# A change to a kernel

A Trainium2 kernel in Tile. Each change is traced through the code before it is run; then its result is given, and at the end why.

## The inputs

From the reference program:

~~~python
kernel_name = 'mk_sandwich_d1_jaxref_r8_e9f66d'
~~~

The reference program's inputs, by name, type and shape:

~~~text
L0_attn_x: float32 [1, 2048, 256]
L0_attn_wq_codes: float32 [256, 2048]
L0_attn_wq_scales: float32 [8, 2048]
L0_attn_bq: float32 [2048]
L0_attn_wk_codes: float32 [256, 2048]
L0_attn_wk_scales: float32 [8, 2048]
L0_attn_bk: float32 [2048]
L0_attn_wv_codes: float32 [256, 2048]
L0_attn_wv_scales: float32 [8, 2048]
L0_attn_bv: float32 [2048]
L0_attn_wo_codes: float32 [2048, 256]
L0_attn_wo_scales: float32 [64, 256]
L0_attn_bo: float32 [256]
L0_ffn_Wr: float32 [256, 8]
L0_ffn_Wg: float32 [8, 256, 176]
L0_ffn_Wu: float32 [8, 256, 176]
L0_ffn_Wd: float32 [8, 176, 256]
~~~

## The kernel

This version passes the check below.

~~~python
from contextlib import ExitStack
import concourse.bass as bass
import concourse.tile as tile
from concourse import bass_isa, mybir
from concourse.masks import make_identity
from concourse._compat import with_exitstack
F32 = mybir.dt.float32
F32R = mybir.dt.float32r
BF = mybir.dt.bfloat16
HP = mybir.dt.float16
I32 = mybir.dt.int32
U32 = mybir.dt.uint32
AF = mybir.ActivationFunctionType
ALU = mybir.AluOpType
AX = mybir.AxisListType
PSUM = bass.MemoryType.PSUM
DRAM = bass.MemoryType.DRAM
S = 2048
D = 256
NH = 16
F = NH * 128
NT = S // 128
E = 8
I = 176
EI = E * I
NCH = EI // 128
EPS = 1e-5
ISQ = 1.0 / 128.0 ** 0.5
XS = 1024.0
PS = 16384.0
POOL_COLS = 512
@with_exitstack
def sandwich(
    ctx: ExitStack,
    tc: tile.TileContext,
    x: bass.AP,
    wq_codes: bass.AP,
    wq_scales: bass.AP,
    bq: bass.AP,
    wk_codes: bass.AP,
    wk_scales: bass.AP,
    bk: bass.AP,
    wv_codes: bass.AP,
    wv_scales: bass.AP,
    bv: bass.AP,
    wo_codes: bass.AP,
    wo_scales: bass.AP,
    bo: bass.AP,
    wr: bass.AP,
    wg: bass.AP,
    wu: bass.AP,
    wd: bass.AP,
    sel: bass.AP,
    sel8: bass.AP,
    out: bass.AP,
):
    nc = tc.nc
    const = ctx.enter_context(tc.tile_pool(name="const", bufs=1))
    dram = ctx.enter_context(tc.tile_pool(name="dram", bufs=1, space=DRAM))
    ot_d = [dram.tile([128, NH, 2, 512], HP, name=f"ot_d{b}") for b in range(4)]
    nhalf = const.tile([128, 4], F32)
    nc.gpsimd.memset(nhalf, -0.5)
    bqT = const.tile([128, NH], F32)
    bkT = const.tile([128, NH], F32)
    sig = const.tile([128, 4], F32)
    def rstd_of(mv, n, pool):
        v = pool.tile([128, n], F32, name="ln_v")
        nc.vector.tensor_scalar(v, mv[:, :, 1], EPS, None, ALU.add)
        r = pool.tile([128, n], F32, name="ln_r")
        nc.gpsimd.tensor_tensor(r, v, nhalf[:, :n], ALU.pow)
        return r
    manual = ctx.enter_context(tc.manual_schedule())
    ident = const.tile([128, 128], F32)
    ident_h = const.tile([128, 128], HP)
    iota8 = const.tile([128, 8], F32)
    one3 = const.tile([3, 128], F32)
    bvT = const.tile([128, NH], F32)
    bv3 = const.tile([128, NH, 3], BF)
    crow = const.tile([128, D], F32)
    rst = const.tile([128, 2, E], F32)
    rw = const.tile([128, 2, 2, E], F32R)
    res = const.tile([128, 2, NH], F32)
    def tail_consts(i):
        if i == 0:
            nc.sync.dma_start(out=bvT, in_=bv.rearrange("(h p) -> p h", p=128))
            nc.sync.dma_start(out=crow, in_=bo.partition_broadcast(128))
            nc.sync.dma_start(out=rst, in_=wr.rearrange("(kc p) e -> p kc e", p=128))
            make_identity(nc, ident)
            nc.gpsimd.iota(iota8, [[1, 8]], base=0, channel_multiplier=0,
                           allow_small_or_imprecise_dtypes=True)
            nc.gpsimd.memset(one3, 1.0)
        else:
            nc.gpsimd.tensor_copy(ident_h, ident)
            nc.gpsimd.tensor_copy(bv3[:, :, 0], bvT)
            nc.gpsimd.tensor_tensor(res[:, 0], bvT, bv3[:, :, 0], ALU.subtract)
            nc.gpsimd.tensor_copy(bv3[:, :, 1], res[:, 0])
            nc.gpsimd.tensor_tensor(res[:, 1], res[:, 0], bv3[:, :, 1], ALU.subtract)
            nc.gpsimd.tensor_copy(bv3[:, :, 2], res[:, 1])
            nc.gpsimd.tensor_copy(rw[:, 0], rst)
            nc.gpsimd.tensor_tensor(rw[:, 1], rst, rw[:, 0].bitcast(F32), ALU.subtract)
    small = ctx.enter_context(tc.tile_pool(name="small", bufs=4))
    proj_ctx = ExitStack()
    xpool = proj_ctx.enter_context(tc.tile_pool(name="xT", bufs=1, side="right"))
    xnT = xpool.tile([128, NT, 4, 128], HP)
    wpool = proj_ctx.enter_context(tc.tile_pool(name="w", bufs=2, side="right"))
    stage = proj_ctx.enter_context(tc.tile_pool(name="stage", bufs=1, side="right"))
    W = {}
    raw = {}
    def load_w(p, which, pool, eng, sbufs=1):
        codes, scales = {
            "q": (wq_codes, wq_scales),
            "k": (wk_codes, wk_scales),
            "v": (wv_codes, wv_scales),
        }[which]
        cols = bass.ts(p, 256)
        sc = pool.tile([128, 2, 256], F32, name="st_s", bufs=sbufs)
        sv = scales.rearrange("(kc b) n -> b kc n", b=4)
        for b in range(4):
            eng.dma_start(
                out=sc[32 * b : 32 * b + 32],
                in_=sv[b : b + 1, :, cols].to_broadcast([32, 2, 256]),
            )
        cd = pool.tile([128, 2, 256], F32, name="st_c", bufs=sbufs)
        eng.dma_start(
            out=cd, in_=codes.rearrange("(kc p) n -> p kc n", p=128)[:, :, cols]
        )
        raw[(p, which)] = (sc, cd)
    def scale_s(which):
        f = sig[:, 1:2] if which == "v" else 1.0 / XS
        ps, sc, cd = raw[(0, which)]
        nc.scalar.activation(sc, ps, AF.Copy, scale=f)
        raw[(0, which)] = (sc, cd)
    def dequant(p, which):
        sc, cd = raw.pop((p, which))
        f = sig[:, 1:2] if which == "v" else 1.0 / XS
        if p > 0:
            nc.gpsimd.tensor_scalar(sc, sc, f, 1.0, ALU.mult, ALU.mult)
        w = wpool.tile([128, 2, 256], BF, name="w" + which)
        nc.gpsimd.tensor_tensor(w, cd, sc, ALU.mult)
        W[(p, which)] = w
    psS = ctx.enter_context(tc.tile_pool(name="psS", bufs=3, space=PSUM))
    psA = ctx.enter_context(tc.tile_pool(name="psA", bufs=1, space=PSUM))
    kqv = ctx.enter_context(tc.tile_pool(name="kqv", bufs=2))
    soft_ctx, pt_ctx = ExitStack(), ExitStack()
    K = {}
    Q = {}
    V = {}
    pending = []
    def flush():
        while pending:
            pending.pop(0)()
    def proj_psum(tag):
        if tag == "s":
            return psS.tile([128, 2, 512], F32, name="pjs", tag="s", bufs=3)[:, 0]
        return psA.tile([128, 512], F32, name="pj", tag=tag)
    def proj_qk(which, h, b, tag="pj"):
        w = W[(h // 2, which)]
        bias = (bqT if which == "q" else bkT)[:, h : h + 1]
        ps = proj_psum(tag)
        col = bass.ts(h % 2, 128)
        n = 0
        for kc in range(2):
            for hl in range(2):
                nc.tensor.matmul(
                    ps, w[:, kc, col], xnT[:, 4 * b : 4 * b + 4, hl * 2 + kc, :],
                    start=(n == 0), stop=(n == 3),
                )
                n += 1
        t = kqv.tile([128, 2, 512], F32R, name=which + "T", bufs=8 if which == "k" else 2)
        nc.scalar.activation(t[:, 0, :], ps, AF.Identity, bias=bias)
        pending.append(lambda: nc.vector.scalar_tensor_tensor(
            t[:, 1, :], ps, bias, t[:, 0, :].bitcast(F32), ALU.add, ALU.subtract
        ))
        (Q if which == "q" else K)[(h, b)] = t
    def proj_v(p, t0, n, tag="pj"):
        w = W[(p, "v")]
        ps = proj_psum(tag)
        for j in range(n):
            i = 0
            for kc in range(2):
                for hl in range(2):
                    nc.tensor.matmul(
                        ps[:, bass.ts(j, 256)], xnT[:, t0 + j, hl * 2 + kc, :],
                        w[:, kc, :], start=(i == 0), stop=(i == 3),
                    )
                    i += 1
        if t0 % 4 == 0:
            V[(p, t0 // 4)] = kqv.tile([128, 2, 4, 256], HP, name="v", bufs=7)
        v = V[(p, t0 // 4)]
        sl = slice(t0 % 4, t0 % 4 + n)
        psv = ps[:, : n * 256].rearrange("p (t d) -> p t d", d=256)
        nc.scalar.copy(v[:, 0, sl, :], psv)
        pending.append(lambda: nc.vector.tensor_tensor(
            v[:, 1, sl, :], psv, v[:, 0, sl, :], ALU.subtract
        ))
    with tc.tile_pool(name="start", bufs=4) as st:
        xv = x.rearrange("b (c t p) d -> p (b c) t d", p=128, t=4)
        xts = [st.tile([128, 4, D], F32, name="xt") for c in range(4)]
        s8 = st.tile([8, 2, 128], F32, bufs=1)
        smax = st.tile([128, 128], F32, bufs=1)
        sc8 = st.tile([8, 3, 256], F32, bufs=1)
        nc.scalar.dma_start(out=s8, in_=sel8)
        for c in range(4):
            nc.sync.dma_start(out=xts[c], in_=xv[:, c])
        cds = {}
        for i, (which, codes, scales) in enumerate(
            (("k", wk_codes, wk_scales), ("q", wq_codes, wq_scales), ("v", wv_codes, wv_scales))
        ):
            nc.gpsimd.dma_start(out=sc8[:, i], in_=scales[:, 0:256])
            cd = st.tile([128, 2, 256], F32, name="cd0", bufs=3)
            nc.sync.dma_start(
                out=cd, in_=codes.rearrange("(kc p) n -> p kc n", p=128)[:, :, 0:256]
            )
            cds[which] = (i, cd)
        nc.scalar.dma_start(
            out=smax, in_=wv_scales.rearrange("b (c n) -> (b c) n", n=128)
        )
        nc.sync.dma_start(out=bkT, in_=bk.rearrange("(h p) -> p h", p=128))
        nc.sync.dma_start(out=bqT, in_=bq.rearrange("(h p) -> p h", p=128))
        for which, (i, cd) in cds.items():
            ps = psS.tile([128, 2, 512], F32, name="scb", tag="s", bufs=3)
            for kc in range(2):
                nc.tensor.matmul(
                    ps[:, 0, bass.ts(kc, 256)], s8[:, kc], sc8[:, i], start=True, stop=True
                )
            sc = st.tile([128, 2, 256], F32, name="sc0", bufs=3)
            raw[(0, which)] = (ps[:, 0].rearrange("p (k n) -> p k n", k=2), sc, cd)
        sm = st.tile([128, 4], F32, bufs=1)
        mvs, rs, nbs, xns, xhls = {}, {}, {}, {}, {}
        def ln0_stats(c):
            mvs[c] = st.tile([128, 4, 2], F32, name="mv")
            bs = st.tile([128, 4, 6], F32, name="bs")
            for t in range(4):
                nc.vector.bn_stats(bs[:, t], xts[c][:, t, :])
            for t in range(4):
                nc.vector.bn_aggr(mvs[c][:, t, :], bs[:, t])
            v = st.tile([128, 4], F32, name="v0")
            nc.vector.tensor_scalar(
                v, mvs[c][:, :, 1], EPS, 1.0 / (XS * XS), ALU.add, ALU.mult
            )
            rs[c] = st.tile([128, 4], F32, name="r0")
            nc.gpsimd.tensor_tensor(rs[c], v, nhalf, ALU.pow)
        def ln0_nb(c):
            nbs[c] = st.tile([128, 4], F32, name="nb0")
            nc.vector.scalar_tensor_tensor(
                nbs[c], mvs[c][:, :, 0], -1.0, rs[c], ALU.mult, ALU.mult
            )
        def ln0_norm(c, on_act):
            xns[c] = st.tile([128, 4, D], F32, name="xn", bufs=4)
            for t in range(4):
                r = rs[c][:, t : t + 1]
                if on_act:
                    nc.scalar.activation(
                        xns[c][:, t, :], xts[c][:, t, :], AF.Identity,
                        bias=nbs[c][:, t : t + 1], scale=r,
                    )
                else:
                    nc.vector.tensor_scalar(
                        xns[c][:, t, :], xts[c][:, t, :], mvs[c][:, t, 0:1], r,
                        ALU.subtract, ALU.mult,
                    )
        def ln0_high(c, direct=False):
            xhls[c] = st.tile([128, 4, 2, D], HP, name="xhl", bufs=4)
            if not direct:
                nc.scalar.copy(xhls[c][:, :, 0, :], xns[c])
                return
            for t in range(4):
                nc.scalar.activation(
                    xhls[c][:, t, 0, :], xts[c][:, t, :], AF.Identity,
                    bias=nbs[c][:, t : t + 1], scale=rs[c][:, t : t + 1],
                )
        def ln0_low(c, eng):
            eng.tensor_tensor(
                xhls[c][:, :, 1, :], xns[c], xhls[c][:, :, 0, :], ALU.subtract
            )
            nc.sync.dma_start_transpose(
                out=xnT[:, 4 * c : 4 * c + 4].rearrange("p t j q -> p (t j) q"),
                in_=xhls[c].rearrange("p t l d -> p (t l d)"),
            )
        ln0_stats(0)
        ln0_stats(1)
        scale_s("k")
        scale_s("q")
        ln0_nb(0)
        ln0_norm(0, False)
        ln0_high(0, True)
        nc.vector.tensor_reduce(sm[:, 0:1], smax, AX.X, ALU.max)
        ln0_nb(1)
        nc.vector.tensor_scalar(sm[:, 1:2], sm[:, 0:1], 1e-30, None, ALU.max)
        nc.gpsimd.partition_all_reduce(
            sm[:, 2:3], sm[:, 1:2], 128, bass_isa.ReduceOp.max
        )
        ln0_norm(1, True)
        ln0_high(1)
        ln0_stats(2)
        dequant(0, "k")
        nc.vector.tensor_scalar(
            sm.bitcast(I32)[:, 3:4], sm.bitcast(I32)[:, 2:3], 0x7F800000, None,
            ALU.bitwise_and,
        )
        ln0_low(0, nc.vector)
        nc.vector.tensor_scalar(sig[:, 2:3], sm[:, 3:4], 0.125, None, ALU.mult)
        ln0_stats(3)
        dequant(0, "q")
        ln0_nb(2)
        ln0_high(2, True)
        nc.vector.reciprocal(sig[:, 0:1], sig[:, 2:3])
        ln0_low(1, nc.vector)
        nc.vector.tensor_scalar(sig[:, 1:2], sig[:, 0:1], 1.0 / XS, None, ALU.mult)
        ln0_nb(3)
        ln0_high(3, True)
        scale_s("v")
        ln0_norm(2, False)
        ln0_low(2, nc.vector)
        ln0_norm(3, False)
        ln0_low(3, nc.vector)
        dequant(0, "v")
        proj_qk("k", 0, 0, "s")
        proj_qk("q", 0, 0)
        flush()
        proj_qk("k", 0, 1, "s")
        flush()
        proj_v(0, 0, 2, "pv")
        proj_v(0, 2, 2)
        flush()
    pt = pt_ctx.enter_context(tc.tile_pool(name="pt", bufs=2, reuse_waits="tile"))
    soft = soft_ctx.enter_context(tc.tile_pool(name="soft", bufs=2, reuse_waits="tile"))
    PT = {}
    def scores_half(h, t, half, m):
        q = Q[(h, t // 4)]
        qc = bass.ts(t % 4, 128)
        s = psS.tile([128, 2, 512], F32, name="s")
        for j in range(2):
            k = K[(h, 2 * half + j)]
            nc.tensor.matmul(s[:, j, :], q[:, 0, qc], k[:, 0, :], start=True, stop=False)
            nc.tensor.matmul(s[:, j, :], q[:, 0, qc], k[:, 1, :], start=False, stop=False)
        for j in range(2):
            k = K[(h, 2 * half + j)]
            nc.tensor.matmul(s[:, j, :], q[:, 1, qc], k[:, 0, :], start=False, stop=True)
        nc.vector.tensor_reduce(
            m[:, half : half + 1], s.rearrange("p a b -> p (a b)"), AX.X, ALU.max
        )
        return s
    def negmax(m):
        nc.vector.tensor_scalar(
            m[:, 2:3], m[:, 0:1], m[:, 1:2], -ISQ, ALU.max, ALU.mult
        )
    def softmax(h, t, ss, m):
        p = soft.tile([128, S], F32, name="p")
        for half in range(2):
            nc.scalar.activation(
                p[:, bass.ts(half, 1024)], ss[half].rearrange("p a b -> p (a b)"),
                AF.Exp, bias=m[:, 2:3], scale=ISQ, accum_out=m[:, 3 + half : 4 + half],
            )
        return p
    def recip(m):
        nc.vector.tensor_scalar(
            m[:, 5:6], m[:, 3:4], m[:, 4:5], 1.0 / PS, ALU.add, ALU.mult
        )
        nc.vector.reciprocal(m[:, 6:7], m[:, 5:6])
    def high_part(h, t, m, p):
        ph = soft.tile([128, S], HP, name="ph", bufs=3)
        nc.scalar.activation(ph, p, AF.Copy, scale=m[:, 6:7])
        if t % 4 == 0:
            PT[(h, t // 4)] = pt.tile([128, 4, 32, 128], HP, name="pt")
        nc.sync.dma_start_transpose(
            out=PT[(h, t // 4)][:, t % 4, 0:16, :], in_=ph
        )
        return ph
    CV = S - POOL_COLS
    def low_part(h, t, m, p, ph):
        pl = soft.tile([128, S], HP, name="pl")
        nc.vector.scalar_tensor_tensor(
            pl[:, :CV], p[:, :CV], m[:, 6:7], ph[:, :CV], ALU.mult, ALU.subtract
        )
        if CV < S:
            pr = soft.tile([128, POOL_COLS], F32, name="pr", bufs=1)
            nc.gpsimd.tensor_scalar(pr, p[:, CV:], m[:, 6:7], 1.0, ALU.mult, ALU.mult)
            nc.gpsimd.tensor_tensor(pl[:, CV:], pr, ph[:, CV:], ALU.subtract)
        nc.sync.dma_start_transpose(
            out=PT[(h, t // 4)][:, t % 4, 16:32, :], in_=pl
        )
    pvps = {}
    def pv_part(h, b, c0, c1):
        d = PT[(h, b)]
        if c0 == 0:
            pvps[(h, b)] = psA.tile([128, 512], F32, name="pv")
        ps = pvps[(h, b)]
        dc = bass.ts(h % 2, 128)
        for c in range(c0, c1):
            v = V[(h // 2, c // 4)]
            vh, vl = v[:, 0, c % 4, dc], v[:, 1, c % 4, dc]
            nc.tensor.matmul(ps, vh, d[:, :, c, :], start=(c == 0), stop=False)
            nc.tensor.matmul(ps, vh, d[:, :, 16 + c, :], start=False, stop=False)
            nc.tensor.matmul(ps, vl, d[:, :, c, :], start=False, stop=(c == 15))
        if c1 == 16:
            if (h, b) == (NH - 1, 3):
                o = kqv.tile([128, 2, 512], HP, name="o_last", tag="v", bufs=7)
            else:
                o = soft.tile([128, 2, 512], HP, name="o", bufs=1)
            nc.scalar.activation(o[:, 0, :], ps, AF.Copy, scale=1.0 / PS)
            nc.vector.scalar_tensor_tensor(
                o[:, 1, :], ps, 1.0 / PS, o[:, 0, :], ALU.mult, ALU.subtract
            )
            nc.gpsimd.dma_start(out=ot_d[b][:, h], in_=o)
    QK = {0: ("q", 0, 1), 2: ("k", 1, 0), 4: ("q", 0, 2), 6: ("k", 1, 1),
          8: ("q", 0, 3), 10: ("k", 1, 2), 12: ("q", 1, 0), 14: ("k", 1, 3)}
    def fill(h, t):
        p = h // 2
        if h == 0 and t < 6:
            proj_v(0, 4 + 2 * t, 2, "pv")
        if t in QK:
            kind, dh, b = QK[t]
            if h + dh < NH:
                proj_qk(kind, h + dh, b)
        elif h % 2 == 0:
            if t in (3, 5) and h > 0:
                proj_v(p, 12 + (t - 3) // 2, 1)
            elif t == 7 and h > 0:
                proj_v(p, 14, 2)
            elif t >= 9 and p + 1 < NH // 2:
                proj_v(p + 1, (t - 9) // 2, 1)
        elif p + 1 < NH // 2:
            proj_v(p + 1, 4 + t // 2, 1)
    def pv_unit(u):
        n, e = divmod(u - PVLAG, 8)
        if 0 <= n < 4 * NH:
            pv_part(n // 4, n % 4, 2 * e, 2 * e + 2)
    wo = []
    so = wo_scales.rearrange("(h b) n -> b h n", b=4)
    co = wo_codes.rearrange("(h p) n -> p h n", p=128)
    wo_raw = {}
    def load_wo(j, pool, tags, bufs):
        hs = slice(2 * j, 2 * j + 2)
        sc = pool.tile([128, 2, D], F32, name="wos", tag=tags[0], bufs=bufs)
        for b in range(4):
            nc.scalar.dma_start(
                out=sc[32 * b : 32 * b + 32],
                in_=so[b : b + 1, hs].to_broadcast([32, 2, D]),
            )
        cd = pool.tile([128, 2, D], F32, name="woc", tag=tags[1], bufs=bufs)
        nc.sync.dma_start(out=cd, in_=co[:, hs])
        wo_raw[j] = (sc, cd)
    def dequant_wo(j):
        sc, cd = wo_raw.pop(j)
        if j % 4 == 0:
            wo.append(kqv.tile([128, 8, D], BF, name="wo", tag="v", bufs=7))
        hs = slice(2 * (j % 4), 2 * (j % 4) + 2)
        nc.gpsimd.tensor_tensor(wo[j // 4][:, hs], cd, sc, ALU.mult)
    def bias_row():
        pb = psA.tile([128, 512], F32, name="pb", tag="pj")
        for h in range(NH):
            nc.tensor.matmul(
                pb[:3, :D], bv3[:, h, :], wo[h // 8][:, h % 8, :],
                start=(h == 0), stop=(h == NH - 1),
            )
        b3 = small.tile([3, D], F32, name="b3", bufs=1)
        nc.scalar.copy(b3, pb[:3, :D])
        return b3
    def bias_row2(b3):
        pb2 = psA.tile([128, 512], F32, name="pb2", tag="pj")
        nc.tensor.matmul(pb2[:, :D], one3, b3, start=True, stop=True)
        nc.vector.tensor_tensor(crow, pb2[:, :D], crow, ALU.add)
    def split_piece(dst, stg, on_pool):
        nc.scalar.copy(dst[0], stg)
        eng = nc.gpsimd if on_pool else nc.vector
        eng.tensor_tensor(dst[1], stg, dst[0].bitcast(F32), ALU.subtract)
    gu_raw = {}
    def load_gu(src, i, pool, tag, bufs, eng=None):
        kc, eh = divmod(i, 2)
        stg = pool.tile([128, 4, I], F32, name="gu_raw", tag=tag, bufs=bufs)
        (eng or nc.sync).dma_start(
            out=stg,
            in_=src.rearrange("e (kc p) i -> kc p e i", p=128)[kc][:, 4 * eh : 4 * eh + 4],
        )
        return stg
    def split_gu(dst, i, stg, on_pool):
        kc, eh = divmod(i, 2)
        cs = slice(4 * I * eh, 4 * I * eh + 4 * I)
        split_piece(
            (dst[:, 0, kc, cs], dst[:, 1, kc, cs]),
            stg.rearrange("p e i -> p (e i)"), on_pool,
        )
    OIN = {}
    def load_oi(b, half, j, tag="kT"):
        oi = kqv.tile(
            [128, 4, 2, 256], HP, name="oi", tag=tag, bufs={"kT": 8, "v": 7, "qT": 2}[tag]
        )
        nc.sync.dma_start(
            out=oi, in_=ot_d[b][:, 4 * j : 4 * j + 4, :, bass.ts(half, 256)]
        )
        OIN[(b, half, j)] = oi
    PVLAG = 13
    NS = NH * NT
    prev = None
    gw = selt = None
    gst = {}
    WO_LOAD = (0, 2, 4, 6, 8)
    WG_LOAD = (7, 9, 10, 11)
    def late(t):
        nonlocal gw, selt
        if t in WO_LOAD:
            load_wo(3 + WO_LOAD.index(t), kqv, ("kT", "kT"), 8)
        if t - 1 in WO_LOAD:
            dequant_wo(3 + WO_LOAD.index(t - 1))
        if t == 13:
            bias_row2(gst.pop("b3"))
        if t == 12:
            gst["b3"] = bias_row()
        if t == 9:
            proj_ctx.close()
            rp = ctx.enter_context(tc.tile_pool(name="gw", bufs=1, side="right"))
            gw = rp.tile([128, 2, 2, EI], F32R)
            selt = rp.tile([16, EI], HP)
            nc.sync.dma_start(out=selt, in_=sel)
        if 10 <= t < 14:
            split_gu(gw, t - 10, gst.pop(t - 10), True)
        if t in WG_LOAD:
            i = WG_LOAD.index(t)
            gst[i] = load_gu(wg, i, kqv, "kT", 8)
        if t == 9:
            load_oi(0, 1, 0, "v")
        if 11 <= t < 15:
            load_oi(0, 0, t - 11)
        if t == 15:
            load_oi(0, 1, 1, "qT")
    X1 = {}
    XV = x.rearrange("b (c t p) d -> p (b c) t d", p=128, t=4)
    defer = False
    for g in range(NS + 2):
        h, t = divmod(g, NT)
        live = g < NS
        if live:
            if t in (0, 3, 6) and h % 2 == 0 and h + 2 < NH:
                load_w(h // 2 + 1, "vkq"[t // 3], stage, nc.sync)
            m = small.tile([128, 8], F32, name="m", bufs=6)
            s0 = scores_half(h, t, 0, m)
            if g == 0:
                proj_qk("k", 0, 2)
                proj_qk("k", 0, 3, "pv")
                flush()
        if g == NS:
            load_oi(0, 1, 2)
            load_oi(0, 1, 3)
        if prev is not None:
            recip(prev[2])
        flush()
        if defer:
            pv_unit(2 * g - 1)
            defer = False
        pv_unit(2 * g)
        if prev is not None:
            hl = high_part(*prev)
        if live:
            s1 = scores_half(h, t, 1, m)
            negmax(m)
            p = softmax(h, t, (s0, s1), m)
        first = live and (2 * g + 1 - PVLAG) % 8 == 0
        if not first:
            pv_unit(2 * g + 1)
        if prev is not None:
            low_part(*prev, hl)
        if live:
            fill(h, t)
        if first and h == NH - 1:
            defer = True
        elif first:
            pv_unit(2 * g + 1)
        if live:
            prev = (h, t, m, p)
        else:
            prev = None
        if h % 2 == 0 and t in (2, 5, 8) and h + 2 < NH:
            dequant(h // 2 + 1, "vkq"[t // 3])
        if h == 0 and t in (8, 9):
            tail_consts(t - 8)
        if h == NH - 2 and t in (7, 10, 13):
            load_wo((t - 7) // 3, stage, ("st_s", "st_c"), 1)
        if h == NH - 2 and t in (9, 12, 15):
            dequant_wo((t - 9) // 3)
        if h == NH - 1:
            late(t)
        if g == NS:
            X1[0] = kqv.tile([128, 4, D], F32, name="x1_0", tag="kT", bufs=8)
            nc.sync.dma_start(out=X1[0], in_=XV[:, 0])
    UEND = 2 * (NS + 2)
    AT, MV, XT, CT = {}, {}, {}, {}
    OPS = {}
    def aux_psum(shape, dtype, name, tag):
        if tag == "s":
            return psS.tile(shape, dtype, name=name + "_s", tag="s", bufs=3)
        return psA.tile(shape, dtype, name=name, tag=tag)
    def op_mm(b, half, js, tag="pj"):
        if js[0] == 0:
            if half == 0:
                AT[b] = kqv.tile([128, 4, D], F32, name="at", tag="qT", bufs=2)
                MV[b] = small.tile([128, 4, 2], F32, name="mv")
            OPS[(b, half)] = aux_psum([128, 2, D], F32, "op", tag)
        ps = OPS[(b, half)]
        for j in js:
            oi = OIN.pop((b, half, j))
            for t in range(2):
                for hh in range(4):
                    for hl in range(2):
                        nc.tensor.matmul(
                            ps[:, t], oi[:, hh, hl, bass.ts(t, 128)],
                            wo[j // 2][:, 4 * (j % 2) + hh, :],
                            start=(j == 0 and t == 0 and hh == 0 and hl == 0),
                            stop=(j == 3 and t == 1 and hh == 3 and hl == 1),
                        )
        if js[-1] == 3:
            at = AT[b]
            tt = slice(2 * half, 2 * half + 2)
            nc.vector.scalar_tensor_tensor(
                at[:, tt], ps, sig[:, 2:3],
                crow.unsqueeze(1).to_broadcast([128, 2, D]), ALU.mult, ALU.add,
            )
            stats(at, MV[b], 2 * half, 2 * half + 2)
    def op_pass(b, half, tag="pj"):
        op_mm(b, half, (0, 1, 2, 3), tag)
    def stats(src, mv, t0, t1):
        bs = small.tile([128, 4, 6], F32, name="bs")
        for t in range(t0, t1):
            nc.vector.bn_stats(bs[:, t], src[:, t, :])
        for t in range(t0, t1):
            nc.vector.bn_aggr(mv[:, t, :], bs[:, t])
    def norm(dst, src, mv, r):
        for t in range(4):
            nc.vector.tensor_scalar(
                dst[:, t, :], src[:, t, :], mv[:, t, 0:1], r[:, t : t + 1],
                ALU.subtract, ALU.mult,
            )
    R1, R2, MV2 = {}, {}, {}
    def ln_a(b):
        R1[b] = rstd_of(MV[b], 4, small)
    def ln_b1(b):
        norm(AT[b], AT[b], MV[b], R1[b])
        nc.vector.tensor_tensor(X1[b], AT[b], X1[b], ALU.add)
    def ln_b2(b):
        MV2[b] = small.tile([128, 4, 2], F32, name="mv2")
        stats(X1[b], MV2[b], 0, 4)
        R2[b] = rstd_of(MV2[b], 4, small)
    def ln_c(b):
        norm(AT[b], X1[b], MV2[b], R2[b])
    def tr(b, kc, tag="pj"):
        xn = AT[b]
        if kc == 0:
            XT[b] = tl.tile([128, 2, 2, 512], F32R, name="xT", bufs=2)
        xT = XT[b]
        ps = aux_psum([128, 512], F32, "trp", tag)
        for t in range(4):
            nc.tensor.transpose(ps[:, bass.ts(t, 128)], xn[:, t, bass.ts(kc, 128)], ident)
        nc.scalar.copy(xT[:, 0, kc], ps)
        nc.vector.tensor_tensor(xT[:, 1, kc], ps, xT[:, 0, kc].bitcast(F32), ALU.subtract)
    LGT, LG, CHL = {}, {}, {}
    def router_a(b, tag="pj"):
        xT = XT[b]
        ps = aux_psum([8, 512], F32, "rp", tag)
        n = 0
        for kc in range(2):
            for a, w in ((0, 0), (1, 0), (0, 1)):
                nc.tensor.matmul(
                    ps, rw[:, w, kc, :], xT[:, a, kc, :], start=(n == 0), stop=(n == 5)
                )
                n += 1
        LGT[b] = tl.tile([8, 512], F32, name="lgT", tag="sg", bufs=3)
        nc.scalar.copy(LGT[b], ps)
    def router_b(b, tag="pj"):
        ps = aux_psum([128, 4, 8], F32, "lgp", tag)
        for t in range(4):
            nc.tensor.transpose(ps[:, t], LGT[b][:, bass.ts(t, 128)], ident[:8, :8])
        lg = small.tile([128, 4, 8], F32, name="lg", bufs=1)
        nc.vector.tensor_copy(lg, ps)
        mx = small.tile([128, 4, 8], F32, name="mx", bufs=1)
        ix = small.tile([128, 4, 8], U32, name="ix", bufs=1)
        for t in range(4):
            nc.vector.max(mx[:, t, :], lg[:, t, :])
        for t in range(4):
            nc.vector.max_index(ix[:, t, :], mx[:, t, :], lg[:, t, :])
        d12 = small.tile([128, 4, 2], F32, name="d12", bufs=1)
        nc.vector.tensor_tensor(d12[:, :, 0], mx[:, :, 0], mx[:, :, 1], ALU.subtract)
        nc.vector.tensor_tensor(d12[:, :, 1], mx[:, :, 1], mx[:, :, 0], ALU.subtract)
        w12 = small.tile([128, 4, 2], F32, name="w12", bufs=1)
        nc.scalar.activation(w12, d12, AF.Sigmoid)
        ixf = small.tile([128, 4, 2], F32, name="ixf", bufs=1)
        nc.vector.tensor_copy(ixf, ix[:, :, 0:2])
        LG[b] = (ixf, w12)
    def router_c(b):
        ixf, w12 = LG.pop(b)
        cw = small.tile([128, 2, 4, 8], F32, name="cw", bufs=1)
        chl = small.tile([128, 4, 16], HP, name="chl", bufs=1)
        sh = [128, 2, 4, 8]
        io = iota8.unsqueeze(1).unsqueeze(1).to_broadcast(sh)
        nc.vector.tensor_tensor(
            cw, io, ixf.rearrange("p t j -> p j t").unsqueeze(3).to_broadcast(sh),
            ALU.is_equal,
        )
        nc.vector.tensor_tensor(
            cw, cw, w12.rearrange("p t j -> p j t").unsqueeze(3).to_broadcast(sh), ALU.mult
        )
        nc.vector.tensor_tensor(cw[:, 0], cw[:, 0], cw[:, 1], ALU.add)
        nc.vector.tensor_scalar(cw[:, 1], cw[:, 0], 4096.0, None, ALU.mult)
        nc.vector.tensor_copy(chl[:, :, 0:8], cw[:, 1])
        nc.vector.tensor_tensor(chl[:, :, 8:16], cw[:, 1], chl[:, :, 0:8], ALU.subtract)
        CHL[b] = chl
    def router_d(b):
        chl = CHL.pop(b)
        pc = psA.tile([16, 512], HP, name="pct", tag="pj")
        for t in range(4):
            nc.tensor.transpose(pc[:, bass.ts(t, 128)], chl[:, t, :], ident_h)
        CT[b] = small.tile([16, 512], HP, name="cT", bufs=2)
        nc.scalar.copy(CT[b], pc)
    HS, DPS = {}, {}
    def gate_up(b, c, between=None):
        cs = bass.ts(c, 128)
        xT = XT[b]
        ps = psS.tile([128, 2, 512], F32, name="gup", tag="s", bufs=3)
        for i, w in enumerate((gw, uw)):
            n = 0
            for kc in range(2):
                for a, wl in ((0, 0), (1, 0), (0, 1)):
                    nc.tensor.matmul(
                        ps[:, i], w[:, wl, kc, cs], xT[:, a, kc, :],
                        start=(n == 0), stop=(n == 5),
                    )
                    n += 1
            if i == 0 and between is not None:
                between()
        pc = psA.tile([128, 512], F32, name="cps", tag="pv")
        nc.tensor.matmul(pc, selt[:, cs], CT[b], start=True, stop=True)
        sg = tl.tile([128, 512], F32, name="sg", bufs=3)
        cu = tl.tile([128, 512], F32, name="cu", bufs=2)
        hh = tl.tile([128, 2, 512], F32R, name="hh", bufs=3)
        ends = b == 3 and c >= NCH - 2
        parts = 2 if b == 3 and c == NCH - 1 else 1
        def low(f):
            fs = bass.ts(f, 512 // parts)
            nc.scalar.copy(hh[:, 0, fs], sg[:, fs])
            (nc.vector if ends else nc.gpsimd).tensor_tensor(
                hh[:, 1, fs], sg[:, fs], hh[:, 0, fs].bitcast(F32), ALU.subtract
            )
        for f in range(parts):
            fs = bass.ts(f, 512 // parts)
            nc.scalar.activation(sg[:, fs], ps[:, 0, fs], AF.Sigmoid)
            nc.scalar.copy(cu[:, fs], pc[:, fs])
            nc.vector.tensor_tensor(sg[:, fs], sg[:, fs], ps[:, 0, fs], ALU.mult)
            nc.vector.tensor_tensor(cu[:, fs], cu[:, fs], ps[:, 1, fs], ALU.mult)
            if f > 0:
                low(f - 1)
            nc.vector.tensor_tensor(sg[:, fs], sg[:, fs], cu[:, fs], ALU.mult)
        low(parts - 1)
        HS[(b, c)] = hh
    def down(b, c):
        hh = HS.pop((b, c))
        if c == 0:
            two = psS.tile([128, 4, D], F32, name="dps", tag="s", bufs=3)
            one = psA.tile([128, 2, D], F32, name="dpa", tag="pj") if b == 3 else two
            DPS[b] = (one, two)
        for t in range(4):
            dps = DPS[b][t // 2]
            tc_ = bass.ts(t, 128)
            for i, (a, w) in enumerate(((0, 0), (0, 1), (1, 0))):
                nc.tensor.matmul(
                    dps[:, t, :], hh[:, a, tc_], dw[:, w, c],
                    start=(c == 0 and t % 2 == 0 and i == 0),
                    stop=(c == NCH - 1 and t % 2 == 1 and i == 2),
                )
    YT = {}
    def fin0(b):
        y = kqv.tile([128, 4, D], F32, name="y", tag="v", bufs=7)
        nc.scalar.copy(y, DPS.pop(b)[1])
        YT[b] = y
    MV3, R3 = {}, {}
    def fin1(b):
        MV3[b] = small.tile([128, 4, 2], F32, name="mv3")
        stats(YT[b], MV3[b], 0, 4)
        R3[b] = rstd_of(MV3[b], 4, small)
    def fin2(b):
        y = YT[b]
        norm(y, y, MV3[b], R3[b])
        nc.vector.tensor_tensor(y, y, X1[b], ALU.add)
        nc.sync.dma_start(
            out=OV[:, b], in_=y
        )
    def loads(b):
        for half in range(2):
            for j in range(4):
                load_oi(b, half, j)
    def fin_last(b):
        y = kqv.tile([128, 4, D], F32, name="y", tag="v", bufs=7)
        mv = small.tile([128, 4, 2], F32, name="mv3")
        r = []
        for half, dps in enumerate(DPS[b]):
            t0 = 2 * half
            stats(dps, mv, t0, t0 + 2)
            r.append(rstd_of(mv[:, t0 : t0 + 2], 2, small))
        nb = small.tile([128, 2], F32, name="nb", bufs=1)
        for t in range(2):
            nc.vector.tensor_scalar(
                y[:, t, :], DPS[b][0][:, t, :], mv[:, t, 0:1], r[0][:, t : t + 1],
                ALU.subtract, ALU.mult,
            )
        nc.vector.scalar_tensor_tensor(
            nb, mv[:, 2:4, 0], -1.0, r[1], ALU.mult, ALU.mult
        )
        for t in range(2):
            nc.scalar.activation(
                y[:, 2 + t, :], DPS[b][1][:, 2 + t, :], AF.Identity,
                bias=nb[:, t : t + 1], scale=r[1][:, t : t + 1],
            )
        for half in range(2):
            ts_ = slice(2 * half, 2 * half + 2)
            nc.vector.tensor_tensor(y[:, ts_], y[:, ts_], X1[b][:, ts_], ALU.add)
            nc.sync.dma_start(out=OV[:, b, ts_], in_=y[:, ts_])
    OV = out.rearrange("b (c t p) d -> p (b c) t d", p=128, t=4)
    pv_unit(UEND)
    soft_ctx.close()
    nc.scalar.activation(sig[:, 3:4], sig[:, 2:3], AF.Sigmoid)
    uwp = ctx.enter_context(tc.tile_pool(name="uw", bufs=1, side="right", reuse_waits="tile"))
    ust = [load_gu(wu, i, uwp, "raw", 2) for i in range(2)]
    uw = uwp.tile([128, 2, 2, EI], F32R)
    for j in range(4):
        load_oi(1, 0, j)
    op_pass(0, 0, "s")
    op_pass(0, 1, "s")
    ln_a(0)
    ln_b1(0)
    for i in range(2):
        split_gu(uw, i, ust[i], False)
        ust.append(load_gu(wu, i + 2, uwp, "raw", 2))
    for j in range(4):
        load_oi(1, 1, j)
    ln_b2(0)
    for u in range(UEND + 1, UEND + 9):
        pv_unit(u)
    for i in range(2, 4):
        split_gu(uw, i, ust[i], True)
    ln_c(0)
    pt_ctx.close()
    tl = ctx.enter_context(tc.tile_pool(name="tl", bufs=1, reuse_waits="tile"))
    dw = tl.tile([128, 2, NCH, D], F32R)
    dsrc = wd.rearrange("e i d -> (e i) d").rearrange("(c p) d -> p c d", p=128)
    def load_d(c0):
        stg = uwp.tile([128, 4, D], F32, name="draw", tag="raw", bufs=2)
        c1 = min(c0 + 4, NCH)
        nc.sync.dma_start(out=stg[:, : c1 - c0], in_=dsrc[:, c0:c1])
        return stg, c0, c1
    def split_d(stg, c0, c1):
        split_piece((dw[:, 0, c0:c1], dw[:, 1, c0:c1]), stg[:, : c1 - c0], True)
    for b in range(1, 4):
        X1[b] = tl.tile([128, 4, D], F32, name=f"x1_{b}")
        nc.sync.dma_start(out=X1[b], in_=XV[:, b])
    d0, d1 = load_d(0), load_d(4)
    op_mm(1, 0, (0, 1), "s")
    tr(0, 0, "s")
    tr(0, 1, "s")
    op_mm(1, 0, (2, 3), "s")
    router_a(0)
    op_mm(1, 1, (0, 1), "s")
    router_b(0)
    split_d(*d0)
    router_c(0)
    split_d(*d1)
    op_mm(1, 1, (2, 3), "s")
    ln_a(1)
    d2 = load_d(8)
    PREP = {
        0: [ln_c],
        1: [lambda b: tr(b, 0)],
        2: [lambda b: tr(b, 1)],
        3: [router_a],
        4: [router_b],
        5: [router_c],
        6: [router_d],
    }
    PREP2 = {
        5: [lambda b: op_pass(b, 0)],
        7: [lambda b: op_pass(b, 1)],
        8: [ln_a],
        9: [ln_b1],
        10: [ln_b2],
    }
    FIRST = {
        0: [lambda: ln_b1(1)],
        1: [lambda: ln_b2(1)],
        2: [lambda: ln_c(1), lambda: split_d(*d2), lambda: op_pass(2,0)],
        3: [lambda: op_pass(2,1), lambda: loads(3)],
        4: [lambda: tr(1,0)],
        5: [lambda: tr(1,1)],
        6: [lambda: router_a(1)],
        7: [lambda: router_b(1)],
        8: [lambda: router_c(1), lambda: ln_a(2)],
        9: [lambda: router_d(1), lambda: ln_b1(2)],
        10: [lambda: ln_b2(2)],
    }
    FIN = {2: fin1, 3: fin2}
    loads(2)
    for q in range(4 * NCH + 2):
        b, c = divmod(q, NCH)
        if b < 4:
            gate_up(b, c, (lambda: router_d(0)) if q == 0 else None)
        if q >= 2:
            pb, pc_ = divmod(q - 2, NCH)
            down(pb, pc_)
            if pc_ == NCH - 1 and pb < 3:
                fin0(pb)
        if b == 0:
            for f in FIRST.get(c, []):
                f()
        elif b < 3:
            for f in PREP.get(c, []):
                f(b + 1)
        if b == 1:
            for f in PREP2.get(c, []):
                f(b + 2)
        if 0 < b < 4 and c in FIN:
            FIN[c](b - 1)
    fin_last(3)
_INS = [
    "L0_attn_x", "L0_attn_wq_codes", "L0_attn_wq_scales", "L0_attn_bq",
    "L0_attn_wk_codes", "L0_attn_wk_scales", "L0_attn_bk",
    "L0_attn_wv_codes", "L0_attn_wv_scales", "L0_attn_bv",
    "L0_attn_wo_codes", "L0_attn_wo_scales", "L0_attn_bo",
    "L0_ffn_Wr", "L0_ffn_Wg", "L0_ffn_Wu", "L0_ffn_Wd",
]
def kernel(**inputs):
    import numpy as np
    import concourse.bacc as bacc
    from concourse.bass_utils import run_bass_kernel_spmd
    nc = bacc.Bacc("TRN2", target_bir_lowering=False, num_devices=1)
    arrays, args = {}, []
    def add(name, a):
        a = np.ascontiguousarray(a)
        arrays[name] = a
        args.append(
            nc.dram_tensor(name, a.shape, mybir.dt.from_np(a.dtype), kind="ExternalInput").ap()
        )
    for name in _INS:
        add(f"in_{name}", inputs[name])
    sel = np.zeros((16, EI), np.float16)
    for e in range(E):
        sel[e, e * I : (e + 1) * I] = 2.0 ** -12
        sel[8 + e, e * I : (e + 1) * I] = 2.0 ** -12
    add("const_sel", sel)
    sel8 = np.zeros((8, 2, 128), np.float32)
    for kc in range(2):
        for p in range(128):
            sel8[4 * kc + p // 32, kc, p] = 1.0
    add("const_sel8", sel8)
    args.append(nc.dram_tensor("out_0", (1, S, D), F32, kind="ExternalOutput").ap())
    with tile.TileContext(nc) as tc:
        sandwich(tc, *args)
    r = run_bass_kernel_spmd(nc, [arrays], core_ids=[0])
    return r.results[0]["out_0"]
~~~

## The check

Each version is built for the chip and then run in the instruction-level simulator with its race detector on. The run must end, and the outputs must be finite and agree with the reference within bounds. A version can fail by a data race, a semaphore race, a deadlock, NaN or inf, wrong values, a read of memory that it has not written, or a refusal by the build. The simulator fills memory that was never written with NaN and refuses most reads of bytes that still belong to an earlier tile. Tile gives a tile its slot at its first write; tiles of one tag take their slots in the order in which the code first writes them, while other ready work may be reordered; a deadlock over slots is found when the kernel is built.

## Change 1, to the kernel above

~~~diff
--- before.py
+++ after.py
@@ -490,7 +490,7 @@
             out=oi, in_=ot_d[b][:, 4 * j : 4 * j + 4, :, bass.ts(half, 256)]
         )
         OIN[(b, half, j)] = oi
-    PVLAG = 13
+    PVLAG = 11
     NS = NH * NT
     prev = None
     gw = selt = None
~~~

### Trace

1. The diff has one hunk: `PVLAG = 13` becomes 11. It alters `n, e = divmod(u - PVLAG, 8)` in `pv_unit` and `first = live and (2 * g + 1 - PVLAG) % 8 == 0`. Touched: the times at which `pv_part` reads PT and V tiles, the first write of each `psA` tile of tag `pv` (pool bufs=1), the `o` tiles, the stores to `ot_d`, and the tail units after `UEND`. No shape or operand changes.

2. New timetable. Block n = 4h+b starts at u = 8n+11 = 2g+1, so g = 4n+5 (before: 8n+13, g = 4n+6). Its unit e=7 is u = 8n+18, at g = 4n+9 through `pv_unit(2 * g)`. The next block starts at u = 8n+19, in the same iteration, at the odd unit. Eleven is odd like thirteen, so `first` still picks the block starts, now at g%4 == 1.

3. Is PT complete when a block starts? Rows t = 4n..4n+3 go through `high_part`/`low_part` one iteration later, the last at g = 4n+4. The start at g = 4n+5 comes after it in code order, so the PT reads have writers. Closed.

4. Is V there? For h=0, `proj_v(0, 4 + 2 * t, 2, "pv")` runs at t=0..5, so chunks 14 and 15 are emitted at g=5, while unit e=7 reads them at g=9. For even h > 0, chunks 12, 13 and 14-15 are emitted at t=3, 5 and 7. The readers e=6 and e=7 of block 4h run at t=8 and t=9. Closed for missing data.

5. Who else uses the single `pv` slot near the first block? At h=0, `if h == 0 and t < 6: proj_v(0, 4 + 2 * t, 2, "pv")` takes it on every iteration through g=5. `proj_psum` allocates it with `psA.tile([128, 512], F32, name="pj", tag=tag)`. Each such tile has two readers: `nc.scalar.copy(v[:, 0, sl, :], psv)`, emitted at once, and the VectorE subtraction, put on `pending` and emitted by the next `flush()`.

6. Iteration g=5 by hand: `first` is (11-11)%8 == 0, true. `fill(0, 5)` emits the projection of chunks 14-15 into the `pv` tile and appends its subtraction to `pending`. Then `elif first: pv_unit(2 * g + 1)` runs `pv_unit(11)`: n=0, e=0, `pv_part(0, 0, 0, 2)`. With `c0 == 0` it takes `psA.tile([128, 512], F32, name="pv")`, the same tag and only slot, and emits its matmuls. No `flush()` lies between. Under 13 the start was at g=6, after that iteration's `flush()`, and `fill(0, 6)` uses tag `pj`.

7. Is this only a delay? The new tile's first matmul needs the release of the old tile, which needs the pending VectorE subtraction. That subtraction is emitted in g=6 at `flush()`, after `s0 = scores_half(h, t, 0, m)`. That call emits score matmuls on TensorE, behind the `pv` matmuls, and `nc.vector.tensor_reduce` on VectorE, ahead of the subtraction.

8. The region is under `tc.manual_schedule()`, taken here to keep code order per engine. The ring is: `pv` matmul waits for the subtraction; the subtraction is behind the `tensor_reduce` of g=6; that reduce waits for the g=6 score matmuls; those are behind the `pv` matmul. The Trainium skill has MATMULs start and complete in program order, and VectorE's queue strict FIFO, so neither engine can step past. The ring closes.

9. Could it surface as stale data instead? The slot is given at the first write, and here the old tile's last reader is still to come, so the slot cannot be handed over before that reader. The fault is a slot wait. Only a builder that reorders the g=6 scores ahead of the `pv` matmul would escape; the implementation of `manual_schedule` is not printed.

10. Remaining places: later block starts share an iteration with e=7 of the preceding block, whose ACT and VectorE readers are emitted directly, so the slot frees there. The tail: block 63 covers u = 515..522, reached by g=257, `pv_unit(UEND)` and 517..524; n=64 is ignored. Block 60 ends at u=498, g=249, before `late(9)` loads `ot_d[0]`. These close.

11. Forecast: the certain fault under code order is the `pv` slot cycle at g=5/g=6, met when the build places slots. A deadlock is expected before any value is computed.

Verdict before the run: it deadlocks (chance of passing: 5 in 100).

### Result

The version deadlocked.

~~~text
DeadlockException: Deadlock detected!
Tile pv_630 (needed by I-631, InstMatmult from kernel.py::393) is waiting for a slot of tag 'pv' (without tag= or offset=, a tile's tag is its name) of pool 'psA' (bufs=1); all of that tag's slots are held by pj_620.
If the tiles on a line above must be live at the same time, raise bufs= for their tag or give some of them another tag.
  line 951, in kernel: with tile.TileContext(nc) as tc:
~~~

## Trying a fix

Steps 5 to 8 found this: pv_630 is block 0's accumulator from `pv_unit(11)` at g=5, and pj_620 is the tile taken by `fill(0, 5)`, whose subtraction is still on `pending`. The repair emits that reader before `pv_unit` claims the slot.

~~~diff
--- before.py
+++ after.py
@@ -566,4 +566,5 @@
             defer = True
         elif first:
+            flush()
             pv_unit(2 * g + 1)
         if live:
~~~

The added `flush()` puts the VectorE subtraction ahead of the score reduce of g=6. It needs only the projection matmuls and the ScalarE copy, both emitted earlier, so no ring remains. At later starts it merely moves a `pj` subtraction forward. The deferred starts of the last head already follow a flush. PT and V writers precede their readers, and no tile or byte is added. A hidden slot order in the tail is the remaining risk. Chance of passing: 91 in 100.

The patched version passed the check.

The run confirms that emitting the pending reader first removes the slot deadlock with `PVLAG = 11` kept; the patched version was not run on a chip. The patch cures the fault. The build needs the extra `flush()` only at g=5; at later starts that have a `pj` subtraction pending, it gives up that subtraction's place behind the next score reduce. Moving the t=5 projection to tag `pj` is another place to mend, untried.

## Why change 1 failed

The deciding rule comes from the message and the code: a one-slot tag passes to its next tile only after the old tile's last reader, so that reader must not be queued behind work that depends on the new tile's first write.

With 13 the first start, u=13, was the odd unit of g=6. The `flush()` of that iteration had already emitted the subtraction of the last `pv` projection, and `fill(0, 6)` takes tag `pj`.

On a chip. The build stops while the instructions are being ordered, so no program exists and nothing reaches a chip.

The trace in hindsight. The trace's forecast was right. Step 6 decided it, and steps 7 and 8 hold; the patched version, which only adds a `flush()`, bears them out.

Two claims are too broad. Step 2's "in the same iteration, at the odd unit" and step 10's "later block starts share an iteration with e=7" fail for blocks 59 to 62. Their starts fall at g=241, 245, 249 and 253, where `if first and h == NH - 1:` with `defer = True` moves them to the next iteration's `pv_unit(2 * g - 1)`. So step 2's g = 4n+5 is one too low for these blocks, and its g = 4n+9 for e=7 fails for block 63, whose u = 522 runs in the tail after the loop. The slot still frees there. Step 9's "Only a builder that reorders the g=6 scores ahead of the `pv` matmul would escape" is too narrow: moving the subtraction ahead of the g=6 `tensor_reduce` on VectorE breaks the ring too, and the patch does so in the code.

Steps 8 and 9 assumed code order under `manual_schedule`, whose implementation is not printed; both results agree with that.

To carry over. When a lag constant moves the first write of a one-slot tile, check that every deferred reader of the slot's previous tile has been emitted before that write, or at least that no work queued ahead of such a reader depends on the write, through data or through its place in an engine's queue.
